# A change to a kernel

A Trainium2 kernel in raw Bass. Each change is traced through the code before it is run; then its result is given, and at the end why.

## The inputs

From the reference program:

~~~python
kernel_name = 'mk_adaln_d1_jaxref_r8_20db4c'
~~~

The reference program's inputs, by name, type and shape:

~~~text
L0_attn_x: float32 [4, 1024, 128]
L0_attn_in_ln_w: float32 [128]
L0_attn_in_ln_b: float32 [128]
L0_attn_q_ln_w: float32 [128]
L0_attn_q_ln_b: float32 [128]
L0_attn_k_ln_w: float32 [128]
L0_attn_k_ln_b: float32 [128]
L0_attn_out_ln_w: float32 [128]
L0_attn_out_ln_b: float32 [128]
L0_attn_W_in: float32 [128, 512]
L0_attn_W_out: float32 [256, 128]
L0_attn_Wq: float32 [128, 256]
L0_attn_bq: float32 [256]
L0_attn_Wk: float32 [128, 256]
L0_attn_bk: float32 [256]
L0_attn_smear_factor: float32 [16]
L0_attn_log_scale: float32 [16]
L0_ffn_Wg: float32 [8, 128]
L0_ffn_W1: float32 [8, 512, 128]
L0_ffn_b1: float32 [8, 512]
L0_ffn_W2: float32 [8, 128, 512]
L0_ffn_b2: float32 [8, 128]
L0_c: float32 [4, 128]
L0_wmod: float32 [128, 768]
~~~

## The kernel

This version passes the check below. Parts that the changes do not touch are left out, as marked.

~~~python
from contextlib import ExitStack
import numpy as np
import concourse.bass as bass
from concourse import mybir
F32 = mybir.dt.float32
BF16 = mybir.dt.bfloat16
I32 = mybir.dt.int32
U32 = mybir.dt.uint32
ALU = mybir.AluOpType
ACT = mybir.ActivationFunctionType
AX = mybir.AxisListType
B, L, D = 4, 1024, 128
P = 128
NC = L // P
NT = B * NC
DE = 256
H = 16
DH = DE // H
HD = H // 2
E, HID = 8, 512
VW = DH + 1
HV = 8 * VW
EPS = 1e-5
POOL_CHUNKS = (1, 4, 7)
DVE_CHUNKS = (0, 2, 3, 5, 6)
COMBINED = (0, 1, 2, 4, 3, 7, 5, 6)
BEHIND = 2
AHEAD = 2
REGION = B * L + P
XROWS = E * REGION + P
XW = D + 2
FT = (2 * B * L + E * (P - 1)) // P
RING = 8
AFF = 8
TURNS, REST = divmod(FT, RING)
C_ID = 0
C_PM = C_ID + P
C_WQ = C_PM + 2
C_BM = C_WQ + P
C_LAM = C_BM + 2 * HV
C_WK = C_LAM + 2
C_TRI = C_WK + HD
C_ONE = C_TRI + P
C_IOTA = C_ONE + P
C_REG = C_IOTA + E
C_TAU = C_REG + E
C_ROW = C_TAU + FT
C_PAD = C_ROW + 2 * B
C_MASK = C_PAD + 1
C_N = C_MASK + H * P
SM_C = 0
SM_COL = SM_C + B
SM_HV = SM_COL + 6
SM_WG = SM_HV + 2 * H
SM_B1 = SM_WG + E
SM_N = SM_B1 + 4 * E
def slot(h):
    return 4 * (h % 8 // 2) + 2 * (h // 8) + h % 2
def shape_constants():
    slope = (2.0 ** np.linspace(0.0, -8.0, HD)).astype(np.float32).astype(np.float64)
# ... lines 61 to 63 left out
    k[:, C_ID:C_ID + P] = np.eye(P)
    ahead = t[None, :] - t[:, None]
    for h in range(H):
        s, at = rate[h], C_MASK + slot(h) * P
        k[:, at:at + P] = np.where(ahead >= 0, np.exp(-s * np.maximum(ahead, 0)), 0.0)
    for par in range(2):
        k[:, C_PM + par] = (t // DH) % 2 == par
    k[:, C_WQ:C_WQ + P] = np.exp(-rate[t // DH][:, None] * (t[None, :] + 1))
    for half in range(2):
        r = rate[8 * half + t // DH]
        own = (t // DH)[:, None] == np.arange(8)[None, :].repeat(VW, 1)
        k[:, C_BM + half * HV:C_BM + (half + 1) * HV] = own
        k[:, C_LAM + half] = np.exp(-r * P)
    k[:, C_TRI:C_TRI + P] = t[:, None] < t[None, :]
    k[:, C_ONE:C_ONE + P] = 1.0
    k[:, C_IOTA:C_IOTA + E] = np.arange(E)
    k[:, C_REG:C_REG + E] = np.arange(E) * REGION
    k[:, C_TAU:C_TAU + FT] = np.arange(FT)
    for b in range(B):
        for choice in range(2):
            k[:, C_ROW + 2 * b + choice] = choice * B * L + b * P + t
    k[:, C_PAD] = 2 * B * L + t
    k[:, C_WK:C_WK + HD] = np.exp(-rate[None, :HD] * (P - 1 - t)[:, None])
    return k.astype(np.float32)
def until(eng, sem, value):
    if isinstance(value, int) and value <= 0:
        return
    eng.wait_ge(sem, value)
def build(nc, x, small, weights, rows, W_out, W1T, W2T, b2, wmod, consts, out):
    ctx = ExitStack()
    with ctx:
        def sb(name, shape, dt=F32):
            return ctx.enter_context(nc.sbuf_tensor(name, shape, dt))
        def psum(name):
            return ctx.enter_context(nc.psum_tensor(name, [P, 512], F32))
        def sem(name):
            return ctx.enter_context(nc.semaphore(name))
# ... lines 101 to 125 left out
        half = sb("half", [P, B])
        st = sb("st", [P, B, 6])
        mv = sb("mv", [P, AHEAD, B, 2])
        seen = sb("seen", [P, 3])
# ... lines 130 to 135 left out
        qk = sb("qk", [P, 2 * DE])
        mx = sb("mx", [P, 2 * H])
        ex = sb("ex", [P, 2 * DE])
        sm = sb("sm", [P, 2, 2 * H])
        rs = sb("rs", [P, H])
        rk = sb("rk", [P, 2, H])
        k1 = sb("k1", [P, DE])
        k2 = sb("k2", [P, DE])
        kf = sb("kf", [P, 2, DE])
        kp = sb("kp", [P, B, DE])
        kw = sb("kw", [P, P])
        vs = sb("vs", [P, 2, H, VW])
        ps_ = sb("ps_", [P, B, DE])
        ep = sb("ep", [P, B, DE])
        qeo = sb("qeo", [P, 2, 2, 2, P])
        qT = sb("qT", [P, 2, 2 * P])
        qw = sb("qw", [P, 2, P])
        kT = sb("kT", [P, 2, P])
        Pm = sb("Pm", [P, H, P])
# ... lines 155 to 193 left out
        prod = sb("prod", [P, 2, B, E])
        dest = sb("dest", [P, 2, B])
        desti = sb("desti", [P, 2, 2, B], I32)
        ids = sb("ids", [P, B, 2])
        rows_at = tuple(room_[:, 0:2 * B * XW].rearrange("p (b c w) -> p b c w", b=B, c=2) for room_ in (
            work[:, :, :, :].rearrange("p i b d -> p (i b d)"), zT_all[:, :]))
        pad = wmod_sb[:, 0:XW]
        cnt1 = sb("cnt1", [P, E])
        cnti = sb("cnti", [P, E], I32)
        nts = cB[:, 2, 0:E]
        cum = cB[:, 2, E:4 * E].rearrange("p (i e) -> p i e", e=E)
        room = Pm[:, :, :].rearrange("p h i -> p (h i)")
        ge = room[0:1, 0:FT * E].rearrange("p (t e) -> p t e", e=E)
        gn = room[0:1, FT * E:2 * FT * E].rearrange("p (t e) -> p t e", e=E)
        hT = room[:, 0:2 * HID].rearrange("p (u h t) -> p u h t", u=2, h=4)
        moe_at = 2 * B * XW
        w1s = zT_all[:, moe_at:moe_at + 4 * HID].rearrange("p (u h) -> p u h", u=4)
        xT = zT_all[:, moe_at + 4 * HID:moe_at + 4 * HID + 4 * P].rearrange("p (u t) -> p u t", u=4)
        b2s = wraw[:, 4 * P:8 * P].rearrange("p (u d) -> p u d", u=4)
        meta = wmod_sb[0:1, XW:XW + 5 * FT].rearrange("p (i t) -> p i t", i=5)
        meta_i = cB[0:1, :, :].rearrange("p b t -> p (b t)")[:, 0:2 * FT].bitcast(I32).rearrange("p (i t) -> p i t", i=2)
        pad_f = cB[0:1, 2, 4 * E:5 * E]
        pad_i = cB[0:1, 3, 0:E + 1].bitcast(I32)
        xt = state[:, :, :, :].rearrange("p b h w -> p (b h w)")[:, 0:RING * XW].rearrange("p (u w) -> p u w", u=RING)
        ys = kp[:, :, :].rearrange("p b (u d) -> p (b u) d", d=D)
        X = nc.dram_tensor("expert_in", (XROWS, XW), F32).ap()
        Y = nc.dram_tensor("expert_out", (2 * NT * P, D), F32).ap()
        PA, PV, TD, TA, S0, S1, O, M = (psum(n) for n in ("PA", "PV", "TD", "TA", "S0", "S1", "O", "M"))
        S = (S0, S1)
        names = ("w w_k w_c w_mod w_modr w_mask w_out w_wo x_in0 x_in1 x_in2 sigE sigR ce cr cb mp mc mcb mg fold bp bc1 half_ok g1 "
                 "a_st a_mv a_ve a_rs a_y a_m a_st2 a_mv2 a_ve2 a_rs2 a_z a_zT a_za "
                 "zs pqk pvp mx vv vp d e ep1 sp sum r rk eq k2 ka kb k1 kf kw tq tk qT qt qw kt sc pm o u s1 st "
                 "oc g dn av gg tg gt y yc "
                 "b_out n_st n_mv n_ve n_rs n_yt n_xt n_x n_at n_zt n_pr n_af n_zT n_za "
                 "ww wb init c_r c_hT c_hs c_lg c_l c_m8 c_i8 c_if c_pk "
                 "c_us c_gap c_e2 c_w c_ps c_pl c_cnt c_di c_id c_sc "
                 "tile meta padd "
                 "f_seen f_xp f_xT f_ws f_m1 f_h f_m2 f_yb f_y o_v o_x o_pv o_px "
                 + " ".join(f"f_xt{u} f_sc{u}" for u in range(RING)) + " " + " ".join(f"o_ld{i}" for i in range(NC // 2)))
        s = {n: sem("s_" + n) for n in names.split()}
        block = ctx.enter_context(nc.Block())
        def bcast(ap, n):
            return ap.unsqueeze(2).to_broadcast([ap.shape[0], ap.shape[1], n])
        def expert_of(eng, t):
            at = meta_i[0:1, 1, t:t + 1] if isinstance(t, int) else meta_i[0:1, 1, bass.ds(t, 1)]
            return eng.value_load(at, min_val=0, max_val=E - 1)
        def tiles(n):
            every = ((0, n - 3, 0, "x"), (1, n - 2, 0, "y"), (2, n + 8, 4 * AHEAD, "a"), (3, n + 7, 4 * AHEAD, "z"))
            return [(i, m, m - lo, k) for i, m, lo, k in every if lo <= m < NT]
        def norms(n):
            return sum(len(tiles(i)) for i in range(n + 1))
        def affine_range(n):
            these = [i for i, _, _, _ in tiles(n) if i < 3]
            return (these[0], these[-1] + 1) if these else None
        def norm_input(i, m):
            if i == 3:
                return aff[:, (m - 3) % AFF, 2, :]
            return y_all[:, m % 4, :] if i == 1 else x_all[:, m, :]
        def h_tile(m):
            return aff[:, m % AFF, 0, :]
        def h_chunk(g):
            return aff[:, 4 * g % AFF:4 * g % AFF + 4, 0, :]
        def routed(c):
            return not isinstance(c, int) or c >= BEHIND
        def last_chunk(g):
            return int(isinstance(g, int) and g == NC - 1)
        def z_there(n):
            return not isinstance(n, int) or 4 * AHEAD <= n + 6 < NT
        def carried(n):
            return min(n, NT - B)
        heads = lambda ap: ap.rearrange("p (h f) -> p h f", f=DH)
        def outputs(c, choice):
            if c < NC // 2:
                return y_all[:, 8 * c + 4 * choice:8 * c + 4 * choice + 4, :]
            at = (8 * (c - NC // 2) + 4 * choice) * D
            return w1T[:, at:at + B * D].rearrange("p (b d) -> p b d", b=B)
        @block.sync
        def _(sp):
            def load_x(c):
                sp.dma_start(x_all[:, 4 * c:4 * c + 4, :],
                             x[:, c * P:(c + 1) * P, :].rearrange("b p d -> p b d")).then_inc(s[f"x_in{min(c, AHEAD)}"], 16)
            load_x(0)
            sp.dma_start(wraw[:, :], weights).then_inc(s["w"], 16)
            sp.dma_start(cst[:, 0:C_MASK], consts[:, 0:C_MASK]).then_inc(s["w_k"], 16)
            load_x(1)
            sp.dma_start(bqk[:, :], rows[:, 0:2 * DE]).then_inc(s["w_k"], 16)
            sp.dma_start(cst[:, C_MASK:], consts[:, C_MASK:]).then_inc(s["w_mask"], 16)
            sp.dma_start(wo_sb[:, :, :], W_out.rearrange("(h k) d -> k h d", h=2)).then_inc(s["w_wo"], 16)
            sp.dma_start(rowst[:, :], rows[:, 2 * DE:]).then_inc(s["w_out"], 16)
            for c in range(2, NC):
                load_x(c)
            def shift(c, b):
                n = c * 4 + b
                done = n + 1
                until(sp, s["k2"], done)
                sp.dma_start(kp[1:113, b, :], k2[0:112, :]).then_inc(s["ka"], 16)
                sp.dma_start(kp[113:128, b, :], k2[112:127, :]).then_inc(s["ka"], 16)
                until(sp, s["kf"], done)
                sp.dma_start(kp[0:1, b, :], k2[127:128, :]).then_inc(s["kb"], 16)
            for b in range(B):
                shift(0, b)
            sp.dma_start(b2_bc[:, :], b2.rearrange("e d -> (e d)").partition_broadcast(P)).then_inc(s["wb"], 16)
            sp.dma_start(w1T[:, :], W1T).then_inc(s["ww"], 16)
            sp.dma_start(w2T[:, :], W2T).then_inc(s["ww"], 16)
            for c in range(1, NC):
                for b in range(B):
                    shift(c, b)
            sp.wait_ge(s["meta"], 1)
            sp.wait_ge(s["init"], 9)
            for e in range(E + 1):
                r = sp.value_load(pad_i[0:1, e:e + 1], min_val=0, max_val=XROWS - P)
                sp.dma_start(X[bass.ds(r, P), :], pad[:, :]).then_inc(s["padd"], 16)
            sp.wait_ge(s["meta"], 2)
            def row_of(t):
                return sp.value_load(meta_i[0:1, 0, t:t + 1] if isinstance(t, int) else meta_i[0:1, 0, bass.ds(t, 1)],
                                     min_val=0, max_val=XROWS - P)
            def fetch(t, u, turn, r=None):
                r = row_of(t) if r is None else r
                until(sp, s[f"f_sc{u}"], 16 * turn)
                sp.dma_start(xt[:, u, :], X[bass.ds(r, P), :]).then_inc(s[f"f_xt{u}"], 16)
            first_rows = [row_of(t) for t in range(4)]
            sp.wait_ge(s["padd"], 16 * (E + 1))
            sp.wait_ge(s["c_sc"], 16 * 2 * NT)
            for u in range(RING):
                fetch(u, u, 0, first_rows[u] if u < 4 else None)
            with sp.Fori(1, TURNS) as k:
                for u in range(RING):
                    fetch(k * RING + u, u, k)
            for u in range(REST):
                fetch(TURNS * RING + u, u, TURNS)
            for u in range(RING):
                sp.wait_ge(s[f"f_sc{u}"], 16 * (TURNS + (u < REST)))
            for i, c in enumerate(COMBINED):
                for choice in range(2):
                    r0 = choice * NT * P + c * B * P
                    sp.dma_start(outputs(c, choice),
                                 Y[r0:r0 + B * P, :].rearrange("(b p) d -> p b d", p=P)).then_inc(s[f"o_ld{i // 2}"], 16)
            sp.wait_ge(s["b_out"], 16 * NC)
        @block.scalar
        def _(act):
            act.dma_start(smallt[:, :], small).then_inc(s["w_c"], 16)
            act.dma_start(wmod_sb[:, 0:2 * D], wmod[:, 0:2 * D]).then_inc(s["w_mod"], 16)
            act.dma_start(wmod_sb[:, 2 * D:], wmod[:, 2 * D:]).then_inc(s["w_modr"], 16)
            act.wait_ge(s["half_ok"], 2)
            act.activation(seen_a[:, 2:3], half[:, 0:1], ACT.Exp)
            act.wait_ge(s["w_c"], 16)
            act.activation(cE[:, :], cT, ACT.Exp, scale=-1.0).then_inc(s["ce"], 1)
            act.activation(hexp[:, :], hv[:, 0, :], ACT.Exp, scale=-1.0).then_inc(s["sigE"], 1)
            act.activation(deps[:, :], hv[:, 1, :], ACT.Exp, scale=2.0).then_inc(s["sigE"], 1)
            act.wait_ge(s["mp"], 1)
            act.copy(mod[:, 0:2, 0:2 * D], S0[:, :].rearrange("p (b d) -> p b d", b=2)).then_inc(s["mc"], 1)
            act.wait_ge(s["w_k"], 32)
            def take_rest(b):
                act.wait_ge(s["mp"], b + 3)
                act.copy(mod[:, b, 2 * D:], (O, M, S0, S1)[b][:, :]).then_inc(s["mcb"], 1)
            def first_z(c):
                act.wait_ge(s["a_zT"], c + 1)
                act.activation(zT_all[:, c * 512:(c + 1) * 512], TA[:, :], ACT.Identity, bias=1.0).then_inc(s["a_za"], 1)
            def exponential(n):
                until(act, s["d"], n + 1)
                until(act, s["tq"], n)
                until(act, s["k1"], n)
                until(act, s["sum"], n)
                act.activation(ex[:, :], qk[:, :], ACT.Exp).then_inc(s["e"], 1)
            def values(n, b):
                until(act, s["pvp"], n + 1)
                until(act, s["u"], carried(n - 1))
                until(act, s["o"], n - 1)
                act.copy(vs[:, b % 2, :, 0:DH], heads(PV[:, 0:DE])).then_inc(s["vv"], 1)
                until(act, s["sp"], n - 3)
                act.copy(ps_[:, b, :], PV[:, DE:]).then_inc(s["vp"], 1)
                act.activation(ep[:, b, :], PV[:, DE:], ACT.Tanh, scale=0.5).then_inc(s["vp"], 1)
                until(act, s["vp"], 2 * n + 2)
                act.activation(ep[:, b, :], ep[:, b, :], ACT.Identity, bias=1.0).then_inc(s["ep1"], 1)
            def keys(n):
                until(act, s["tk"], n + 1)
                until(act, s["sc"], 4 * n)
                act.copy(kT[:, :, :], TD[:, 2 * P:].rearrange("p (i t) -> p i t", i=2)).then_inc(s["kt"], 1)
            def outputs_T(n):
                until(act, s["o"], n + 1)
                until(act, s["g"], n)
                act.copy(oT[:, :, :], O[:, :]).then_inc(s["oc"], 1)
            def queries(n, b):
                until(act, s["tq"], n + 1)
                until(act, s["qw"], n - 1)
                until(act, s["o"], n - 1)
                act.copy(qT[:, b % 2, :], TD[:, 0:2 * P]).then_inc(s["qT"], 1)
                until(act, s["qT"], n + 1)
                for par in range(2):
                    act.activation(qeo[:, b % 2, :, par, :], qT[:, b % 2, :].rearrange("p (i t) -> p i t", i=2), ACT.Copy,
                                   scale=cst[:, C_PM + par:C_PM + par + 1]).then_inc(s["qt"], 1)
            def normalise(n):
                until(act, s["n_rs"], 2 * n + 2)
                until(act, s["n_pr"], n)
                for i, m, count, k in tiles(n):
                    if k == "z":
                        until(act, s["n_zT"], count)
                    act.activation(nt[:, i, :], norm_input(i, m), ACT.Identity, bias=nshift[:, i:i + 1],
                                   scale=nrs[:, i:i + 1]).then_inc(s[f"n_{k}t"], 1)
            def take_h(g):
                until(act, s["c_hT"], g + 1)
                act.copy(hTs, PV[:, :]).then_inc(s["c_hs"], 1)
            def rows_of(g):
                if not last_chunk(g):
                    until(act, s["c_sc"], 128 * g)
                until(act, s["n_af"], 4 * g + 7)
                act.copy(rows_at[last_chunk(g)][:, :, :, 0:D],
                         h_chunk(g).unsqueeze(2).to_broadcast([P, B, 2, D])).then_inc(s["c_r"], 1)
            def weigh(g):
                until(act, s["c_gap"], g + 1)
                act.activation(e2[:, :], gap[:, :], ACT.Exp).then_inc(s["c_e2"], 1)
            def step(c, b):
                n = c * 4 + b
                nxt = (b + 1) % B
                if n > 0:
                    outputs_T(n - 1)
                if n + 1 < NT:
                    values(n + 1, nxt)
                if n > 0:
                    normalise(n - 1)
                if n + 1 < NT:
                    queries(n + 1, nxt)
                if n > 0:
                    until(act, s["tg"], n)
                    until(act, s["y"], n - 1)
                    act.copy(gT[:, :, :], TA[:, 0:2 * P]).then_inc(s["gt"], 1)
                    if z_there(n):
                        act.activation(zT_all[:, (n + 6) * P:(n + 7) * P], TA[:, 384:512], ACT.Identity,
                                       bias=1.0).then_inc(s["n_za"], 1)
                if n + 2 < NT:
                    exponential(n + 2)
                if b == 0 and routed(c):
                    take_h(c - BEHIND)
                if n + 1 < NT:
                    keys(n + 1)
                if n > 0:
                    until(act, s["y"], n)
                    act.copy(y_all[:, (n - 1) % 4, :], TA[:, 256:256 + D]).then_inc(s["yc"], 1)
                if b == 1 and routed(c):
                    rows_of(c - BEHIND)
                    weigh(c - BEHIND)
# ... lines 435 to 450 left out
            act.wait_ge(s["y"], n - 1)
            act.copy(gT[:, :, :], TA[:, 0:2 * P]).then_inc(s["gt"], 1)
            act.wait_ge(s["y"], n)
            act.copy(y_all[:, (n - 1) % 4, :], TA[:, 256:256 + D]).then_inc(s["yc"], 1)
            normalise(NT - 1)
            take_h(NC - 2)
# ... lines 457 to 464 left out
            def expert(t, u):
                e = expert_of(act, t)
                until(act, s["f_m1"], t + 1)
                until(act, s["f_m2"], t - 1)
                for k in range(4):
                    act.activation(hT[:, u % 2, k, :], S[u % 2][:, k * P:(k + 1) * P], ACT.Gelu,
                                   bias=smallt[:, bass.ds(e * 4 + k + SM_B1, 1)]).then_inc(s["f_h"], 1)
# ... lines 472 to 487 left out
        def _(pool):
# ... lines 489 to 496 left out
            def keys(n):
                until(pool, s["rk"], n + 1)
                until(pool, s["kb"], n * 16)
                pool.tensor_tensor(heads(k2[:, :]), heads(ex[:, DE:]), bcast(rk[:, 1, :], DH),
                                   ALU.mult).then_inc(s["k2"], 1)
                until(pool, s["kf"], n)
                pool.tensor_tensor(heads(k1[:, :]), heads(ex[:, DE:]), bcast(rk[:, 0, :], DH),
                                   ALU.mult).then_inc(s["k1"], 1)
            def silu(n, b):
                until(pool, s["ep1"], n + 1)
                pool.tensor_tensor(ps_[:, b, :], ps_[:, b, :], ep[:, b, :], ALU.mult).then_inc(s["sp"], 1)
            def norm_power(n):
                lo, hi = tiles(n)[0][0], tiles(n)[-1][0] + 1
                until(pool, s["n_ve"], 2 * n + 2)
                pool.tensor_tensor(nrs[:, lo:hi], nve[:, lo:hi], half[:, lo:hi], ALU.pow).then_inc(s["n_rs"], 1)
                until(pool, s["n_rs"], 2 * n + 1)
                pool.tensor_tensor(nshift[:, lo:hi], nmean[:, lo:hi], nrs[:, lo:hi], ALU.mult).then_inc(s["n_rs"], 1)
            on = lambda k, lo=0: not isinstance(k, int) or lo <= k < NT
            def affine_products(n, b):
                if (span := affine_range(n)) is None:
                    return
                lo, hi = span
                for i, m, count, k in tiles(n):
                    if k != "z":
                        until(pool, s[f"n_{k}t"], count + 1)
                pool.tensor_tensor(np_[:, lo:hi, :], nt[:, lo:hi, :], grow[:, b, lo:hi, :], ALU.mult).then_inc(s["n_pr"], 1)
            def affine_sums(n, b):
                if (span := affine_range(n)) is None:
                    return
                lo, hi = span
                at = (n - 3) % AFF
                until(pool, s["n_pr"], n + 1)
                until(pool, s["n_zt"], min(n - AFF + 1, NT - 4 * AHEAD))
                until(pool, s["c_hT"], (n - 3 - AFF) // 4 + 1)
                until(pool, s["c_r"], (n - 3 - AFF) // 4 + 1)
                until(pool, s["n_x"], n - AFF)
                pool.tensor_tensor(aff[:, at, lo:hi, :], np_[:, lo:hi, :], move[:, b, lo:hi, :], ALU.add).then_inc(s["n_af"], 1)
                if on(n - 2):
                    until(pool, s["n_af"], n + 1)
                    xm = x_all[:, n - 2, :]
                    pool.tensor_tensor(xm, xm, aff[:, at, 1, :], ALU.add).then_inc(s["n_x"], 1)
            def send(g, i):
                at, choice, b = last_chunk(g), i // B, i % B
                if i == 0:
                    until(pool, s["c_di"], g + 1)
                pool.indirect_dma_start(
                    X, bass.IndirectOffsetOnAxis(ap=desti[:, at, choice, b:b + 1], axis=0),
                    rows_at[at][:, b, choice, :], None).then_inc(s["c_sc"], 16)
            SENDS = {3: (0, 1, 2), 0: (3, 4, 5), 1: (6, 7)}
            def sends(c, b):
                turn = c - 1 if b < 2 else c
                if routed(turn):
                    for i in SENDS.get(b, ()):
                        send(turn - BEHIND, i)
            def gate(n, b):
                until(pool, s["av"], n + 1)
                until(pool, s["sp"], n + 1)
                until(pool, s["tg"], n)
                pool.tensor_tensor(gg[:, :], av[:, :], ps_[:, b, :], ALU.mult).then_inc(s["gg"], 1)
            def step(c, b):
                n = c * 4 + b
                if n > 0:
                    norm_power(n - 1)
                if c < NC - 1:
                    until(pool, s["kf"], n + 1)
                    until(pool, s["u"], n)
                    pool.tensor_tensor(heads(kw[:, :]), heads(kf[:, b % 2, 0:P]), bcast(cst[:, C_WK:C_WK + HD], DH),
                                       ALU.mult).then_inc(s["kw"], 1)
                if n > 0:
                    gate(n - 1, (b - 1) % B)
                    affine_products(n - 1, (b - 1) % B)
                if n + 1 < NT:
# ... lines 569 to 595 left out
            def scatter(t, u):
                until(pool, s["f_y"], t + 1)
                pool.tensor_tensor(seen_p[:, 1 + u:2 + u], half[:, 0:1], half[:, 0:1], ALU.mult).then_inc(s["f_seen"], 1)
                pool.indirect_dma_start(
                    Y, bass.IndirectOffsetOnAxis(ap=xt[:, u, D + 1:D + 2].bitcast(I32), axis=0),
                    ys[:, u, :], None, bounds_check=2 * NT * P - 1, oob_is_err=False).then_inc(s[f"f_sc{u}"], 16)
            for u in range(RING):
                scatter(u, u)
# ... lines 604 to 617 left out
        def _(dve):
            dve.memset(vs[:, :, :, :], 1.0).then_inc(s["g1"], 1)
            dve.memset(state[:, :, :, :], 0.0).then_inc(s["g1"], 1)
            def layernorm_sums(c, source, st_done, mv_done, ve_done):
                for b in range(B):
                    dve.bn_stats(st[:, b, :], source(b)).then_inc(s[st_done], 1)
                dve.wait_ge(s[st_done], c * 4 + 4)
                for b in range(B):
                    dve.bn_aggr(mv[:, c, b, :], st[:, b, :]).then_inc(s[mv_done], 1)
                dve.wait_ge(s[mv_done], c * 4 + 4)
                dve.tensor_scalar_add(ve[:, c, :], mv[:, c, :, 1], EPS).then_inc(s[ve_done], 1)
            def first_norm(c, dst):
                dve.wait_ge(s["a_rs"], c + 1)
                for b in range(B):
                    dve.tensor_scalar(dst[:, b, :], x_all[:, c * 4 + b, :], mv[:, c, b, 0:1], rstd[:, c, b:b + 1],
                                      ALU.subtract, ALU.mult).then_inc(s["a_y"], 1)
            def modulate_chunk(c, src):
                dve.wait_ge(s["a_y"], c * 4 + 4)
                dve.tensor_tensor(yb[:, :, :], src[:, :, :], mod[:, :, D:2 * D], ALU.mult).then_inc(s["a_m"], 1)
                dve.wait_ge(s["a_m"], 2 * c + 1)
                dve.tensor_tensor(src[:, :, :], yb[:, :, :], mod[:, :, 0:D], ALU.add).then_inc(s["a_m"], 1)
                dve.wait_ge(s["a_m"], 2 * c + 2)
                layernorm_sums(c, lambda b: src[:, b, :], "a_st2", "a_mv2", "a_ve2")
            def second_norm(c, src):
                dve.wait_ge(s["a_rs2"], c + 1)
                until(dve, s["a_zT"], c)
                for b in range(B):
                    dve.tensor_scalar(zt[:, b, :], src[:, b, :], mv[:, c, b, 0:1], rstd[:, c, b:b + 1],
                                      ALU.subtract, ALU.mult).then_inc(s["a_z"], 1)
# ... lines 647 to 687 left out
            def front1(n, b):
                until(dve, s["pqk"], n + 1)
                dve.tensor_reduce(mx[:, :], heads(PA[:, :]), AX.X, ALU.max).then_inc(s["mx"], 1)
                until(dve, s["mx"], n + 1)
                until(dve, s["e"], n)
                dve.tensor_tensor(heads(qk[:, :]), heads(PA[:, :]), bcast(mx[:, :], DH), ALU.subtract).then_inc(s["d"], 1)
            def front2(n, b):
                until(dve, s["e"], n + 1)
                dve.tensor_reduce(sm[:, b % 2, :], heads(ex[:, :]), AX.X, ALU.add).then_inc(s["sum"], 1)
                until(dve, s["sum"], n + 1)
                dve.reciprocal(rs[:, :], sm[:, b % 2, H:]).then_inc(s["r"], 1)
                until(dve, s["r"], n + 1)
                until(dve, s["k1"], n)
                dve.tensor_tensor(rk[:, :, :], sig[:, :, :], rs[:, :].unsqueeze(1).to_broadcast([P, 2, H]),
                                  ALU.mult).then_inc(s["rk"], 1)
            def query_sums(n, b):
                until(dve, s["sum"], n + 1)
                until(dve, s["dn"], 2 * (n - 1))
                dve.tensor_tensor(epsq[:, b % 2, :], deps[:, :], sm[:, b % 2, 0:H], ALU.mult).then_inc(s["eq"], 1)
            def front3(n, b):
                until(dve, s["k1"], n + 1)
                until(dve, s["ka"], n * 32 + 32)
                until(dve, s["kb"], n * 16 - 48)
                if isinstance(n, int) and n == 0:
                    dve.wait_ge(s["half_ok"], 2)
                until(dve, s["u"], carried(n - 1))
                until(dve, s["tk"], n - 1)
                dve.tensor_tensor(kf[:, b % 2, :], k1[:, :], kp[:, b, :], ALU.add).then_inc(s["kf"], 1)
            def back(n, b):
                until(dve, s["g"], n + 1)
                until(dve, s["eq"], n + 1)
                G = M[:, :].rearrange("p (h w) -> p h w", w=32)
                dve.tensor_tensor(den[:, 0, :], G[:, :, DH], epsq[:, b % 2, :], ALU.add).then_inc(s["dn"], 1)
                until(dve, s["dn"], 2 * n + 1)
                dve.reciprocal(den[:, 1, :], den[:, 0, :]).then_inc(s["dn"], 1)
                until(dve, s["dn"], 2 * n + 2)
                until(dve, s["gg"], n)
                dve.tensor_tensor(heads(av[:, :]), G[:, :, 0:DH], bcast(den[:, 1, :], DH), ALU.mult).then_inc(s["av"], 1)
            def queries(n, b):
                until(dve, s["qT"], n + 1)
                until(dve, s["o"], n - 1)
                dve.tensor_tensor(qw[:, b % 2, :], qT[:, b % 2, 0:P], cst[:, C_WQ:C_WQ + P], ALU.mult).then_inc(s["qw"], 1)
            def masked(n, j):
                until(dve, s["sc"], n * 4 + j + 1)
                until(dve, s["o"], n)
                mask = cst[:, C_MASK + 4 * j * P:C_MASK + 4 * (j + 1) * P].rearrange("p (h i) -> p h i", i=P)
                dve.tensor_tensor(Pm[:, 4 * j:4 * j + 4, :], S[j % 2][:, :].rearrange("p (h i) -> p h i", i=P), mask,
                                  ALU.mult).then_inc(s["pm"], 1)
            def carry(n, b):
                until(dve, s["s1"], n + 1)
                until(dve, s["o"], n + 1)
                for half_ in range(2):
                    own = state[:, b, 8 * half_:8 * half_ + 8, 0:VW]
                    dve.scalar_tensor_tensor(own, own, cst[:, C_LAM + half_:C_LAM + half_ + 1],
                                             own_kv[:, 8 * half_:8 * half_ + 8, :], ALU.mult, ALU.add).then_inc(s["st"], 1)
            def products(n):
                until(dve, s["u"], n + 1)
                until(dve, s["st"], 2 * n)
                dve.tensor_tensor(own_kv[:, :, :], M[:, 0:2 * HV].rearrange("p (h w) -> p h w", w=VW),
                                  cst[:, C_BM:C_BM + 2 * HV].rearrange("p (h w) -> p h w", w=VW),
                                  ALU.mult).then_inc(s["s1"], 1)
            def step(c, b):
                n = c * 4 + b
# ... lines 751 to 768 left out
                if n + 2 < NT:
                    front2(n + 2, (b + 2) % B)
                if b == 0 and routed(c):
                    take_logits(c - BEHIND)
                if b == 2 and routed(c):
                    take_places(c - BEHIND)
                statistics(n)
                if b == 1 and routed(c):
                    choose(c - BEHIND)
                if b == 2 and routed(c):
                    settle(c - BEHIND)
            def gates():
# ... lines 781 to 820 left out
            def take_logits(g):
                until(dve, s["c_lg"], g + 1)
                dve.tensor_copy(lg[:, :, :].rearrange("p b e -> p (b e)"), PV[:, 0:B * E]).then_inc(s["c_l"], 1)
            def choose(g):
                until(dve, s["c_l"], g + 1)
                for b in range(B):
                    dve.max(m8[:, b, :], lg[:, b, :]).then_inc(s["c_m8"], 1)
                until(dve, s["c_m8"], g * 4 + 4)
                dve.tensor_tensor(gap[:, :], m8[:, :, 1], m8[:, :, 0], ALU.subtract).then_inc(s["c_gap"], 1)
                for b in range(B):
                    dve.max_index(i8[:, b, :], m8[:, b, :], lg[:, b, :]).then_inc(s["c_i8"], 1)
                until(dve, s["c_i8"], g * 4 + 4)
                dve.tensor_copy(i8f[:, :, :], i8[:, :, 0:2]).then_inc(s["c_if"], 1)
                until(dve, s["c_if"], g + 1)
                iota = cst[:, C_IOTA:C_IOTA + E].unsqueeze(1).to_broadcast([P, B, E])
                for choice in range(2):
                    dve.tensor_tensor(pick[:, choice, :, :], iota, bcast(i8f[:, :, choice], E),
                                      ALU.is_equal).then_inc(s["c_pk"], 1)
                until(dve, s["c_pk"], 2 * g + 2)
                dve.tensor_tensor(used[:, :].rearrange("p (b e) -> p b e", e=E), pick[:, 0, :, :], pick[:, 1, :, :],
                                  ALU.add).then_inc(s["c_us"], 1)
            def take_places(g):
                until(dve, s["c_ps"], g + 1)
                dve.tensor_tensor(posb[:, :, :], PV[:, 0:B * E].rearrange("p (b e) -> p b e", e=E),
                                  count[:, :].unsqueeze(1).to_broadcast([P, B, E]), ALU.add).then_inc(s["c_pl"], 1)
                until(dve, s["c_pl"], 5 * g + 1)
                dve.tensor_tensor(count[:, :], count[:, :], PV[:, B * E:(B + 1) * E], ALU.add).then_inc(s["c_cnt"], 1)
            def settle(g):
                rows = rows_at[last_chunk(g)]
                until(dve, s["c_e2"], g + 1)
                dve.tensor_scalar_add(e3[:, :], e2[:, :], 1.0).then_inc(s["c_w"], 1)
                dve.tensor_tensor(posr[:, :, :], posb[:, :, :],
                                  cst[:, C_REG:C_REG + E].unsqueeze(1).to_broadcast([P, B, E]), ALU.add).then_inc(s["c_pl"], 1)
                if not last_chunk(g):
                    until(dve, s["c_sc"], 128 * g)
                until(dve, s["c_w"], 3 * g + 1)
                dve.reciprocal(rows[:, :, 0, D], e3[:, :]).then_inc(s["c_w"], 1)
                dve.tensor_copy(rows[:, :, :, D + 1].bitcast(I32), ids[:, :, :]).then_inc(s["c_id"], 1)
                until(dve, s["c_pl"], 5 * g + 2)
                for choice in range(2):
                    dve.tensor_tensor(prod[:, choice, :, :], pick[:, choice, :, :], posr[:, :, :],
                                      ALU.mult).then_inc(s["c_pl"], 1)
                until(dve, s["c_w"], 3 * g + 2)
                dve.tensor_tensor(rows[:, :, 1, D], rows[:, :, 0, D], e2[:, :], ALU.mult).then_inc(s["c_w"], 1)
                until(dve, s["c_id"], g + 1)
                dve.tensor_scalar_add(ids[:, :, :], ids[:, :, :], float(B * P))
                until(dve, s["c_pl"], 5 * g + 4)
                dve.tensor_reduce(dest[:, :, :], prod[:, :, :, :], AX.X, ALU.add).then_inc(s["c_pl"], 1)
                until(dve, s["c_pl"], 5 * g + 5)
                until(dve, s["c_w"], 3 * g + 3)
                until(dve, s["c_r"], g + 1)
                dve.tensor_copy(desti[:, last_chunk(g), :, :], dest[:, :, :]).then_inc(s["c_di"], 1)
            dve.wait_ge(s["g1"], 2)
            front1(0, 0)
            modulate_chunk(1, sq)
            front2(0, 0)
            query_sums(0, 0)
            for i, dst in enumerate((grow, move)):
                dve.tensor_copy(dst[:, :, 2, :], mod[:, :, (1 - i) * D:(2 - i) * D]).then_inc(s["init"], 1)
            second_norm(1, sq)
            dve.memset(count[:, :], 0.0).then_inc(s["init"], 1)
            dve.tensor_copy(ids[:, :, :].rearrange("p b c -> p (b c)"), cst[:, C_ROW:C_ROW + 2 * B]).then_inc(s["init"], 1)
            dve.tensor_copy(tri[:, :], cst[:, C_TRI:C_TRI + P]).then_inc(s["init"], 1)
            dve.tensor_copy(one[:, :], cst[:, C_ONE:C_ONE + P]).then_inc(s["init"], 1)
            queries(0, 0)
            front1(1, 1)
            front3(0, 0)
            front2(1, 1)
            dve.wait_ge(s["x_in2"], 16 * (NC - AHEAD))
            dve.wait_ge(s["w_mask"], 16)
            dve.wait_ge(s["init"], 6)
            for c in range(NC):
                for b in range(B):
                    step(c, b)
                    if c == 0 and b == 0:
                        dve.wait_ge(s["mcb"], B)
                        dve.wait_ge(s["a_zT"], AHEAD)
# ... lines 898 to 913 left out
            settle(NC - 1)
            dve.wait_ge(s["c_cnt"], NC)
            dve.tensor_scalar_add(cnt1[:, :], count[:, :], float(P - 1)).then_inc(s["tile"], 1)
            dve.tensor_tensor(pad_f[:, :], count[0:1, :], cst[0:1, C_REG:C_REG + E], ALU.add).then_inc(s["tile"], 1)
# ... lines 918 to 939 left out
            dve.tensor_reduce(meta[:, 1, :], gn[:, :, :], AX.X, ALU.add).then_inc(s["tile"], 1)
            dve.tensor_scalar(meta[:, 2, :], meta[:, 0, :], float(E), None, ALU.is_lt).then_inc(s["tile"], 1)
            dve.wait_ge(s["tile"], 16)
            dve.tensor_tensor(meta[:, 3, :], tau, meta[:, 1, :], ALU.subtract).then_inc(s["tile"], 1)
            dve.wait_ge(s["tile"], 17)
            dve.tensor_tensor(meta[:, 4, :], meta[:, 3, :], meta[:, 2, :], ALU.mult).then_inc(s["tile"], 1)
            dve.tensor_scalar(meta[:, 1, :], meta[:, 0, :], float(REGION), None, ALU.mult).then_inc(s["tile"], 1)
            dve.wait_ge(s["tile"], 19)
            dve.scalar_tensor_tensor(meta[:, 3, :], meta[:, 4, :], float(P), meta[:, 1, :], ALU.mult,
# ... lines 949 to 953 left out
            def stage(t, u):
                e = expert_of(dve, t)
                until(dve, s["f_m1"], t - 3)
                dve.tensor_copy(w1s[:, u % 4, :], w1T[:, bass.ds(e * HID, HID)]).then_inc(s["f_ws"], 1)
                dve.tensor_copy(b2s[:, u % 4, :], b2_bc[:, bass.ds(e * D, D)]).then_inc(s["f_ws"], 1)
                until(dve, s["f_xp"], t + 1)
                dve.tensor_copy(xT[:, u % 4, :], (TA, TD)[u % 2][:, 0:P]).then_inc(s["f_xT"], 1)
            def gated(t, u, turn):
                until(dve, s["f_m2"], t + 1)
                until(dve, s["f_ws"], 2 * t + 2)
                until(dve, s["f_seen"], t - RING + 1)
                until(dve, s[f"f_sc{u}"], 16 * turn)
                dve.tensor_tensor(ys[:, u, :], (O, M)[u % 2][:, 0:D], b2s[:, u % 4, :], ALU.add).then_inc(s["f_yb"], 1)
                until(dve, s["f_yb"], t + 1)
                dve.tensor_scalar_mul(ys[:, u, :], ys[:, u, :], xt[:, u, D:D + 1]).then_inc(s["f_y"], 1)
            def expert(t, u, turn, ahead):
                if ahead > 3:
                    stage(t + 3, u + 3)
                gated(t, u, turn)
# ... lines 973 to 993 left out
        def _(pe):
# ... lines 995 to 1002 left out
            pe.wait_ge(s["w"], 16)
            for bank, lo, hi, i, at in ((PA, 0, DE, 0, 0), (PA, DE, 2 * DE, 1, DE), (PV, 2 * DE, 4 * DE, 2, 0)):
                dst = bank[:, at:at + hi - lo]
                pe.matmul(dst, bcol[:, i, :], wraw[:, lo:hi], start=True, stop=False)
                ins = pe.matmul(dst, bcol[:, 3, :], wcat[:, lo:hi], start=False, stop=True)
            ins.then_inc(s["bp"], 1)
            def first_transposes(c):
                pe.wait_ge(s["a_z"], c * 4 + 4)
                until(pe, s["a_za"], c)
                for b in range(B):
                    ins = pe.transpose(TA[:, b * P:(b + 1) * P], zt[:, b, :], ident)
                ins.then_inc(s["a_zT"], 1)
            pe.wait_ge(s["w_k"], 32)
            first_transposes(0)
            def h_transposes(g):
                until(pe, s["n_af"], 4 * g + 7)
                for b in range(B):
                    ins = pe.transpose(PV[:, b * P:(b + 1) * P], h_tile(4 * g + b), ident)
                ins.then_inc(s["c_hT"], 1)
            def logits(g):
                until(pe, s["c_hs"], g + 1)
                for b in range(B):
                    ins = pe.matmul(PV[:, b * E:(b + 1) * E], hTs[:, b * P:(b + 1) * P], wgT[:, :], start=True, stop=True)
                ins.then_inc(s["c_lg"], 1)
            def places(g):
                until(pe, s["c_us"], g + 1)
                for b in range(B + 1):
                    for a in range(min(b + 1, B)):
                        ins = pe.matmul(PV[:, b * E:(b + 1) * E], (tri if a == b else one)[:, :],
                                        used[:, a * E:(a + 1) * E], start=a == 0, stop=a == min(b, B - 1))
                ins.then_inc(s["c_ps"], 1)
            def front_qk(n, b):
                until(pe, s["d"], n)
                pe.matmul(PA[:, :], zT_all[:, n * P:(n + 1) * P], wcat[:, 0:512], start=True, stop=True).then_inc(s["pqk"], 1)
            def front_vp(n, b):
                until(pe, s["vp"], 2 * n)
                pe.matmul(PV[:, :], zT_all[:, n * P:(n + 1) * P], wcat[:, 512:], start=True, stop=True).then_inc(s["pvp"], 1)
            def queries(n):
                until(pe, s["e"], n + 1)
                until(pe, s["qT"], n)
                for i in range(2):
                    ins = pe.transpose(TD[:, i * P:(i + 1) * P], ex[:, i * P:(i + 1) * P], ident)
                ins.then_inc(s["tq"], 1)
            def scores(n, b, j):
                until(pe, s["pm"], n * 4 + j - 1)
                if isinstance(n, int) and n == 0 and j == 0:
                    pe.wait_ge(s["mcb"], B)
                r = 32 * j
                for half_ in range(2):
                    ins = pe.matmul(S[j % 2][:, half_ * 256:(half_ + 1) * 256], kT[r:r + 32, half_, :],
                                    qeo[r:r + 32, b % 2, half_, :, :], start=True, stop=True)
                ins.then_inc(s["sc"], 1)
            def values(n, b, j):
                until(pe, s["pm"], n * 4 + 2 * (j % 2) + 2)
                if j == 0:
                    until(pe, s["qw"], n + 1)
                    until(pe, s["oc"], n)
                    until(pe, s["st"], 2 * (n - 3))
                    until(pe, s["vv"], n + 1)
                half_ = j // 2
# ... lines 1063 to 1072 left out
            def g_back(n):
                until(pe, s["oc"], n + 1)
                until(pe, s["s1"], carried(n + 1))
                until(pe, s["av"], n)
                for j in range(4):
                    ins = pe.transpose(M[:, j * P:(j + 1) * P], oT[:, j, :], ident)
                ins.then_inc(s["g"], 1)
            def t_gate(n):
                until(pe, s["gg"], n + 1)
                until(pe, s["yc"], n)
                if z_there(n + 1):
                    until(pe, s["n_zt"], n)
                    pe.transpose(TA[:, 384:512], nt[:, 3, :], ident).then_inc(s["n_zT"], 1)
                for i in range(2):
                    ins = pe.transpose(TA[:, i * P:(i + 1) * P], gg[:, i * P:(i + 1) * P], ident)
                ins.then_inc(s["tg"], 1)
            def out_proj(n):
                until(pe, s["gt"], n + 1)
                if z_there(n + 1):
                    until(pe, s["n_za"], n)
                for i in range(2):
                    ins = pe.matmul(TA[:, 256:256 + D], gT[:, i, :], wo_sb[:, i, :], start=i == 0, stop=i == 1)
                ins.then_inc(s["y"], 1)
            def keys(n, b):
                until(pe, s["kf"], n + 1)
                until(pe, s["qT"], n + 1)
                until(pe, s["kt"], n)
                for i in range(2):
                    ins = pe.transpose(TD[:, (2 + i) * P:(3 + i) * P], kf[:, b % 2, i * P:(i + 1) * P], ident)
                ins.then_inc(s["tk"], 1)
            def products(n, b):
                until(pe, s["kw"], n + 1)
                until(pe, s["av"], n)
                for i in range(2):
                    ins = pe.matmul(M[:, i * HV:(i + 1) * HV], kf[:, b % 2, P:] if i else kw[:, :],
                                    vs[:, b % 2, 8 * i:8 * i + 8, :], start=True, stop=True)
                ins.then_inc(s["u"], 1)
# ... lines 1110 to 1175 left out
            for g in (NC - 2, NC - 1):
                pe.wait_ge(s["vp"], 2 * NT)
                until(pe, s["c_cnt"], g)
                h_transposes(g)
# ... lines 1180 to 1182 left out
            def x_transpose(t, u, turn):
                until(pe, s[f"f_xt{u}"], 16 * turn + 16)
                until(pe, s["f_xT"], t - 1)
                pe.transpose((TA, TD)[u % 2][:, 0:P], xt[:, u, 0:D], ident).then_inc(s["f_xp"], 1)
            def up(t, u):
                until(pe, s["f_xT"], t + 1)
                until(pe, s["f_ws"], 2 * t + 2)
                until(pe, s["f_h"], 4 * (t - 1))
                for k in range(4):
                    ins = pe.matmul(S[u % 2][:, k * P:(k + 1) * P], w1s[:, u % 4, k * P:(k + 1) * P], xT[:, u % 4, :],
                                    start=True, stop=True)
                ins.then_inc(s["f_m1"], 1)
            def down(t, u):
                e = expert_of(pe, t)
                until(pe, s["f_h"], 4 * (t + 1))
                until(pe, s["f_yb"], t - 1)
                y = (O, M)[u % 2][:, 0:D]
                for k in range(4):
                    ins = pe.matmul(y, hT[:, u % 2, k, :], w2T[:, bass.ds(e * HID + k * P, P)], start=k == 0, stop=k == 3)
                ins.then_inc(s["f_m2"], 1)
            def expert(t, u, turn, ahead):
                if ahead > 3:
                    x_transpose(t + 3, (u + 3) % RING, turn + (u + 3 >= RING))
                if ahead > 1:
                    up(t + 1, u + 1)
                down(t, u)
# ... lines 1209 to 1221 left out
def kernel(**inputs):
# ... lines 1223 to 1236 left out
    rows = _np.concatenate([every_row(attn(n)) for n in ("bq", "bk", "out_ln_w", "out_ln_b")], 1)
# ... lines 1238 to 1243 left out
    for name, a in laid.items():
        a = _np.ascontiguousarray(a)
        arrays[f"in_{name}_dram"] = a
        args.append(nc.dram_tensor(f"in_{name}_dram", a.shape, _mybir.dt.from_np(a.dtype), kind="ExternalInput").ap())
    out = nc.dram_tensor("out_0_dram", (B, L, D), F32, kind="ExternalOutput").ap()
# ... lines 1249 to 1252 left out
~~~

## The check

Each version is built for the chip and then run in the instruction-level simulator with its race detector on. The run must end, and the outputs must be finite and agree with the reference within bounds. A version can fail by a data race, a semaphore race, a deadlock, NaN or inf, wrong values, a read of memory that it has not written, or a refusal by the build. The simulator fills memory that was never written with NaN and refuses most reads of bytes that still belong to an earlier tile.

## Change 1, to the kernel above

~~~diff
--- before.py
+++ after.py
@@ -222,11 +222,11 @@
         S = (S0, S1)
         names = ("w w_k w_c w_mod w_modr w_mask w_out w_wo x_in0 x_in1 x_in2 sigE sigR ce cr cb mp mc mcb mg fold bp bc1 half_ok g1 "
                  "a_st a_mv a_ve a_rs a_y a_m a_st2 a_mv2 a_ve2 a_rs2 a_z a_zT a_za "
-                 "zs pqk pvp mx vv vp d e ep1 sp sum r rk eq k2 ka kb k1 kf kw tq tk qT qt qw kt sc pm o u s1 st "
+                 "pqk pvp mx vv vp d e ep1 sp sum r rk eq k2 ka kb k1 kf kw tq tk qT qt qw kt sc pm o u s1 st "
                  "oc g dn av gg tg gt y yc "
                  "b_out n_st n_mv n_ve n_rs n_yt n_xt n_x n_at n_zt n_pr n_af n_zT n_za "
                  "ww wb init c_r c_hT c_hs c_lg c_l c_m8 c_i8 c_if c_pk "
-                 "c_us c_gap c_e2 c_w c_ps c_pl c_cnt c_di c_id c_sc "
+                 "c_us c_gap c_e2 c_w c_ps c_pl c_cnt c_di c_id c_sc0 c_sc1 "
                  "tile meta padd "
                  "f_seen f_xp f_xT f_ws f_m1 f_h f_m2 f_yb f_y o_v o_x o_pv o_px "
                  + " ".join(f"f_xt{u} f_sc{u}" for u in range(RING)) + " " + " ".join(f"o_ld{i}" for i in range(NC // 2)))
@@ -255,8 +255,6 @@
             return aff[:, 4 * g % AFF:4 * g % AFF + 4, 0, :]
         def routed(c):
             return not isinstance(c, int) or c >= BEHIND
-        def last_chunk(g):
-            return int(isinstance(g, int) and g == NC - 1)
         def z_there(n):
             return not isinstance(n, int) or 4 * AHEAD <= n + 6 < NT
         def carried(n):
@@ -313,7 +311,8 @@
                 sp.dma_start(xt[:, u, :], X[bass.ds(r, P), :]).then_inc(s[f"f_xt{u}"], 16)
             first_rows = [row_of(t) for t in range(4)]
             sp.wait_ge(s["padd"], 16 * (E + 1))
-            sp.wait_ge(s["c_sc"], 16 * 2 * NT)
+            for i in range(2):
+                sp.wait_ge(s[f"c_sc{i}"], 16 * NT)
             for u in range(RING):
                 fetch(u, u, 0, first_rows[u] if u < 4 else None)
             with sp.Fori(1, TURNS) as k:
@@ -394,10 +393,9 @@
                 until(act, s["c_hT"], g + 1)
                 act.copy(hTs, PV[:, :]).then_inc(s["c_hs"], 1)
             def rows_of(g):
-                if not last_chunk(g):
-                    until(act, s["c_sc"], 128 * g)
+                until(act, s[f"c_sc{g % 2}"], 128 * (g // 2))
                 until(act, s["n_af"], 4 * g + 7)
-                act.copy(rows_at[last_chunk(g)][:, :, :, 0:D],
+                act.copy(rows_at[g % 2][:, :, :, 0:D],
                          h_chunk(g).unsqueeze(2).to_broadcast([P, B, 2, D])).then_inc(s["c_r"], 1)
             def weigh(g):
                 until(act, s["c_gap"], g + 1)
@@ -536,12 +534,12 @@
                     xm = x_all[:, n - 2, :]
                     pool.tensor_tensor(xm, xm, aff[:, at, 1, :], ALU.add).then_inc(s["n_x"], 1)
             def send(g, i):
-                at, choice, b = last_chunk(g), i // B, i % B
+                at, choice, b = g % 2, i // B, i % B
                 if i == 0:
                     until(pool, s["c_di"], g + 1)
                 pool.indirect_dma_start(
                     X, bass.IndirectOffsetOnAxis(ap=desti[:, at, choice, b:b + 1], axis=0),
-                    rows_at[at][:, b, choice, :], None).then_inc(s["c_sc"], 16)
+                    rows_at[at][:, b, choice, :], None).then_inc(s[f"c_sc{g % 2}"], 16)
             SENDS = {3: (0, 1, 2), 0: (3, 4, 5), 1: (6, 7)}
             def sends(c, b):
                 turn = c - 1 if b < 2 else c
@@ -846,13 +844,12 @@
                 until(dve, s["c_pl"], 5 * g + 1)
                 dve.tensor_tensor(count[:, :], count[:, :], PV[:, B * E:(B + 1) * E], ALU.add).then_inc(s["c_cnt"], 1)
             def settle(g):
-                rows = rows_at[last_chunk(g)]
+                rows = rows_at[g % 2]
                 until(dve, s["c_e2"], g + 1)
                 dve.tensor_scalar_add(e3[:, :], e2[:, :], 1.0).then_inc(s["c_w"], 1)
                 dve.tensor_tensor(posr[:, :, :], posb[:, :, :],
                                   cst[:, C_REG:C_REG + E].unsqueeze(1).to_broadcast([P, B, E]), ALU.add).then_inc(s["c_pl"], 1)
-                if not last_chunk(g):
-                    until(dve, s["c_sc"], 128 * g)
+                until(dve, s[f"c_sc{g % 2}"], 128 * (g // 2))
                 until(dve, s["c_w"], 3 * g + 1)
                 dve.reciprocal(rows[:, :, 0, D], e3[:, :]).then_inc(s["c_w"], 1)
                 dve.tensor_copy(rows[:, :, :, D + 1].bitcast(I32), ids[:, :, :]).then_inc(s["c_id"], 1)
@@ -869,7 +866,7 @@
                 until(dve, s["c_pl"], 5 * g + 5)
                 until(dve, s["c_w"], 3 * g + 3)
                 until(dve, s["c_r"], g + 1)
-                dve.tensor_copy(desti[:, last_chunk(g), :, :], dest[:, :, :]).then_inc(s["c_di"], 1)
+                dve.tensor_copy(desti[:, g % 2, :, :], dest[:, :, :]).then_inc(s["c_di"], 1)
             dve.wait_ge(s["g1"], 2)
             front1(0, 0)
             modulate_chunk(1, sq)
~~~

### Trace

1. Hunks in order.
   - Names: `zs` and `c_sc` leave; `c_sc0`, `c_sc1` arrive. The semaphore total is unchanged.
   - `last_chunk` is deleted.
   - SP: one wait for 1024 becomes two waits for `16 * NT` = 512.
   - ACT `rows_of`: buffer `rows_at[g % 2]`, wait on `c_sc{g % 2}` for `128 * (g // 2)`, now for every g.
   - Pool `send`: `desti` slot, row buffer and semaphore all go by `g % 2`.
   - DVE `settle`: the same buffer, wait and `desti` slot.

2. Names. Is any removed name still used? In the printed code `c_sc` stood in SP, `rows_of`, `send` and `settle`, and `last_chunk` in the last three; all are rewritten. `zs` has no printed use. ACT's 435 to 450 and 457 to 464 and Pool's 569 to 595 are left out, so a use there cannot be judged.

3. Is g always a Python int, as the f-string needs? DVE runs `for c in range(NC)`. ACT's step calls `tiles`, and `carried` takes `min(n, NT - B)`, which want integers. Each printed call gives an int.

4. Counts. Each chunk sends 8 DMAs of 16, so 128. The chunks of the same parity before g number g // 2.
   - g=0 and g=1: target 0, and `until` returns.
   - g=2: `c_sc0` >= 128, which is all of chunk 0.
   - g=5: `c_sc1` >= 256, chunks 1 and 3.
   - g=7: `c_sc1` >= 384, chunks 1, 3 and 5.
   - SP's end: 4 chunks of each parity, 512 each, the full total.
   
   Could chunk g's own increments satisfy chunk g's wait early? `send(g, 0)` waits for `c_di` >= g+1. That increment follows settle(g)'s own `c_sc` wait and `until(dve, s["c_r"], g + 1)`, and `c_r` follows ACT's wait. So at either wait only chunks g-2 and older can have incremented, and the target is their whole sum. The Trainium skill's DMA page warns that partial increments of two DMAs on one semaphore can fill an intermediate count; here the full sum of everything issued is awaited, so all of it has landed.

5. Buffer 0, the view of `work`. It now serves g = 0, 2, 4, 6. Its first writes are at g=0, in the same place as before. At g=2 ACT and DVE each wait for chunk 0's sends before overwriting. Chunk 1 can still be in flight then, but it reads the other buffer.

6. Buffer 1 is `zT_all[:, 0:2 * B * XW]`: 2*4*130 = 1040 columns, tiles 0 to 7 and the first 16 columns of tile 8. Before, it was touched only at g=7; now g=1 writes it during c=3, b=1, n=13. Can PE still be reading tile 8? ACT's step at n=13 runs `values(14, ...)`, which waits `pvp` >= 15, so `front_vp` of tiles 0 to 14 has finished. It then runs `exponential(15)`, which waits `d` >= 16; the DVE instruction that gives that came after `until(dve, s["pqk"], n + 1)` = 16, so `front_qk` of tiles 0 to 15 has finished. `rows_of(1)` comes after both in the same step, so the reads of tiles 0 to 8 are done.

7. Can a later write to the z tiles land on the rows? `first_z(c)` fills the first chunks, whose tiles PE has consumed by `pvp` 15. `n_za` writes tile n+6: tile 8 at n=2, tile 19 at n=13, tile 31 at n=25. Nothing printed returns to columns below 1040 after n=2.

8. DVE's write into `zT_all` at g=1 comes in settle(1), at n=14: columns D and D+1 of each row. Is it ordered after PE? settle first waits `c_e2` >= 2; ACT's `weigh(1)` gives it and stands after `rows_of(1)` and its waits. ACT writes 0:D, DVE writes D and D+1, disjoint.

9. Are the 130 columns of each row complete before the send? 0:D for both choices by `rows_of` (`c_r` >= g+1). Column D of choice 0 by the reciprocal and of choice 1 by the third `c_w` increment, awaited as 3g+3. D+1 by `c_id` >= g+1. All precede the copy into `desti`, which gives `c_di`. For g=1: `c_w` 6, `c_id` 2, `c_r` 2. Nothing unwritten is sent.

10. `desti[:, g % 2]`. Can settle(3) overwrite indices that chunk 1's DMAs still read? settle(3) has waited `c_sc1` >= 128 earlier in its own body, so those DMAs are complete. Slot 1 at g=7 follows chunk 5 by the 384 wait.

11. What did the dropped full wait protect besides rows and `desti`? `e2`: `weigh(g)` waits `c_gap` g+1, given after settle(g-1), which had waited `c_w` for its last read of `e2`. `gap`: choose(g) follows settle(g-1)'s `c_e2` wait. `pick`, `posr`, `prod` and `dest` stay on DVE with their own counts. `aff` slots are held by `c_r` and `c_hT`, unchanged. Chunks g-1 and g may now scatter into `X` together; their destinations are distinct rows, positions coming from running `count`, and chunks 6 and 7 could already overlap before.

12. Can a wait hang? At g=7 the new waits ask for chunk 5's sends, whose own wait is for `c_di` >= 6, given by settle(5). In the old code `rows_of(6)` and settle(6) asked for 128*6, those same sends, and settle(6) precedes settle(7). Other chunks wait for older sends than before. Pool's tail is unseen, but its demands did not grow.

13. The expert stage. `w1s` begins at `moe_at` = 1040, exactly past buffer 1, and `xT` at 3088 ends at 3600. Chunk 7's sends may still read columns below 1040 while `w1s` fills, disjointly. SP fetches `X` only after both 512s, so both parities have landed.

14. Weighing: counts, slots and buffers agree by parity. The riskiest new access is ACT's write of `zT_all` columns 0 to 1039 at n=13; `until(act, s["pvp"], n + 1)` in `values`, with the `d` wait of `exponential`, closes it. What remains is an unseen use of a removed name. The forecast is a pass.

Verdict before the run: it passes the check (chance of passing: 90 in 100).

### Result

The version passed the check. It also gave the right result on a Trainium2 chip.

## Why change 1 passed

A near version failed with a semaphore race:

~~~text
SemaphoreRace: Activation (I-1525) waits for semaphore $214 s_c_sc >= 128, which can be met by Pool (I-3439) (incremented it to 16), Pool (I-3442) (incremented it to 32), Pool (I-3445) (incremented it to 48), Pool (I-3478) (incremented it to 64), Pool (I-3481) (incremented it to 80), Pool (I-3484) (incremented it to 96), Pool (I-3517) (incremented it to 112), Pool (I-3520) (incremented it to 128) and also by Pool (I-3584) (incremented it to 144), Pool (I-3587) (incremented it to 160), Pool (I-3590) (incremented it to 176), Pool (I-3623) (incremented it to 192), Pool (I-3626) (incremented it to 208), Pool (I-3629) (incremented it to 224), Pool (I-3662) (incremented it to 240), Pool (I-3665) ( [cut]
~~~

From that version to this one:

~~~diff
--- before.py
+++ after.py
@@ -223,9 +223,9 @@
         names = ("w w_k w_c w_mod w_modr w_mask w_out w_wo x_in0 x_in1 x_in2 sigE sigR ce cr cb mp mc mcb mg fold bp bc1 half_ok g1 "
                  "a_st a_mv a_ve a_rs a_y a_m a_st2 a_mv2 a_ve2 a_rs2 a_z a_zT a_za "
-                 "zs pqk pvp mx vv vp d e ep1 sp sum r rk eq k2 ka kb k1 kf kw tq tk qT qt qw kt sc pm o u s1 st "
+                 "pqk pvp mx vv vp d e ep1 sp sum r rk eq k2 ka kb k1 kf kw tq tk qT qt qw kt sc pm o u s1 st "
                  "oc g dn av gg tg gt y yc "
                  "b_out n_st n_mv n_ve n_rs n_yt n_xt n_x n_at n_zt n_pr n_af n_zT n_za "
                  "ww wb init c_r c_hT c_hs c_lg c_l c_m8 c_i8 c_if c_pk "
-                 "c_us c_gap c_e2 c_w c_ps c_pl c_cnt c_di c_id c_sc "
+                 "c_us c_gap c_e2 c_w c_ps c_pl c_cnt c_di c_id c_sc0 c_sc1 "
                  "tile meta padd "
                  "f_seen f_xp f_xT f_ws f_m1 f_h f_m2 f_yb f_y o_v o_x o_pv o_px "
@@ -312,5 +312,6 @@
             first_rows = [row_of(t) for t in range(4)]
             sp.wait_ge(s["padd"], 16 * (E + 1))
-            sp.wait_ge(s["c_sc"], 16 * 2 * NT)
+            for i in range(2):
+                sp.wait_ge(s[f"c_sc{i}"], 16 * NT)
             for u in range(RING):
                 fetch(u, u, 0, first_rows[u] if u < 4 else None)
@@ -393,5 +394,5 @@
                 act.copy(hTs, PV[:, :]).then_inc(s["c_hs"], 1)
             def rows_of(g):
-                until(act, s["c_sc"], 128 * (g - 1))
+                until(act, s[f"c_sc{g % 2}"], 128 * (g // 2))
                 until(act, s["n_af"], 4 * g + 7)
                 act.copy(rows_at[g % 2][:, :, :, 0:D],
@@ -539,5 +540,5 @@
                 pool.indirect_dma_start(
                     X, bass.IndirectOffsetOnAxis(ap=desti[:, at, choice, b:b + 1], axis=0),
-                    rows_at[at][:, b, choice, :], None).then_inc(s["c_sc"], 16)
+                    rows_at[at][:, b, choice, :], None).then_inc(s[f"c_sc{g % 2}"], 16)
             SENDS = {3: (0, 1, 2), 0: (3, 4, 5), 1: (6, 7)}
             def sends(c, b):
@@ -849,5 +850,5 @@
                 dve.tensor_tensor(posr[:, :, :], posb[:, :, :],
                                   cst[:, C_REG:C_REG + E].unsqueeze(1).to_broadcast([P, B, E]), ALU.add).then_inc(s["c_pl"], 1)
-                until(dve, s["c_sc"], 128 * (g - 1))
+                until(dve, s[f"c_sc{g % 2}"], 128 * (g // 2))
                 until(dve, s["c_w"], 3 * g + 1)
                 dve.reciprocal(rows[:, :, 0, D], e3[:, :]).then_inc(s["c_w"], 1)
~~~

With two row buffers in rotation, chunk g may overwrite `rows_at[g % 2]` only after chunk g-2's eight sends have landed, while chunk g-1's sends may still be in flight. The place where this breaks most easily is the wait for that.

The near version kept one semaphore: `until(act, s["c_sc"], 128 * (g - 1))`. At g=2 that asks for 128. Chunk 0's eight increments reach 128, but chunk 1's sends increment the same semaphore and are ordered neither behind this wait nor behind chunk 0's increments. The message says so: Activation's wait for `s_c_sc >= 128` can be met by Pool's increments to 16 through 128 and also by those to 144, 160 and on. A count of 128 then need not mean that chunk 0 has landed.

In this version `.then_inc(s[f"c_sc{g % 2}"], 16)` splits the count by parity, and `until(act, s[f"c_sc{g % 2}"], 128 * (g // 2))` awaits every increment that chunks of that parity have issued so far. Chunk g's own sends cannot come early: `until(pool, s["c_di"], g + 1)` holds them behind settle(g), which waits for the same count and for `c_r`. SP's two waits for 512 cover all 64 sends.

The trace in hindsight. The forecast was right. Step 4 decided it: per-parity targets 0, 0, 128, 256 and 384, and `c_di` holding back chunk g's own increments. It names the partial-count hazard that the near version met. Step 11 is sound: "chunks 6 and 7 could already overlap before" is right, since the old chunk 7 skipped the wait, and "`weigh(g)` waits `c_gap` g+1, given after settle(g-1)" also holds, settle(g-1) standing at b=2 of the chunk before. Step 2 left hidden uses of removed names open and step 12 left Pool's tail open; the pass settles both. Steps 6 and 7, on the earlier use of `zT_all`, were borne out in this run.

To carry over. When a buffer goes from one slot to two with DMAs of both slots in flight, check that each slot's reuse wait asks for all of that slot's DMAs issued so far, and that every increment it does not count is ordered after the wait or after the increments it counts; otherwise a shared count can be filled by the other slot's increments.
